# A change to a kernel

A Trainium2 kernel in raw Bass. Each change is traced through the code before it is run; then its result is given, and at the end why.

## The inputs

From the reference program:

~~~python
kernel_name = 'mk_prb_d1_jaxref_r2_8673b1'
~~~

The reference program's inputs, by name, type and shape:

~~~text
L0_attn_x: float32 [4, 4096, 512]
L0_attn_Wq: float32 [512, 512]
L0_attn_bq: float32 [512]
L0_attn_Wk: float32 [512, 512]
L0_attn_Wv: float32 [512, 512]
L0_attn_bv: float32 [512]
L0_attn_Wo: float32 [512, 512]
L0_attn_bo: float32 [512]
L0_attn_lna_w: float32 [512]
L0_attn_lnc_w: float32 [32]
L0_attn_lnd_w: float32 [32]
L0_attn_Wlq: float32 [32, 32]
L0_attn_blq: float32 [32]
L0_attn_Wlk: float32 [32, 32]
L0_attn_blk: float32 [32]
L0_attn_Wlv: float32 [32, 32]
L0_attn_blv: float32 [32]
L0_attn_temp: float32 []
L0_attn_threshold: float32 []
L0_attn_factor: float32 []
L0_ffn_Win: float32 [512, 64]
L0_ffn_bin_: float32 [64]
L0_ffn_W1: float32 [64, 16]
L0_ffn_b1: float32 [64, 16]
L0_ffn_W2: float32 [64, 16]
L0_ffn_b2: float32 [64]
L0_ffn_Wout: float32 [64, 512]
L0_ffn_bout: float32 [512]
~~~

## The kernel

This version passes the check below. Parts that the changes do not touch are left out, as marked.

~~~python
from contextlib import ExitStack
import concourse.bass as bass
from concourse import mybir
F32 = mybir.dt.float32
F32R = mybir.dt.float32r
ACT = mybir.ActivationFunctionType
ALU = mybir.AluOpType
AX = mybir.AxisListType
P = 128
RING = 6
AHEAD = 2
PLACES = 32
QD = 32
EPS = 1e-5
ROUNDS = 3
def residual_block(nc, x, Wq, bq, Wk, Wv, bv, Wo, bo, lna_w, lnc_w, lnd_w, Wlq, blq, Wlk, blk, Wlv, blv,
                   temp, threshold, factor, Win, bin_, W1, b1, W2, b2, Wout, bout, out):
    B, T, D = x.shape
    M, INNER = W1.shape
    HD = Wlq.shape[0]
    H = D // HD
    DC = D // P
    TPP = 8
    BLK = TPP // 2 * P
    QH = BLK // QD // 2
    PAIR = 2 * BLK
    N = B * T // PAIR
    MH = M // 2
    HG = P // MH
    HK = INNER // HG
    assert 2 * M == P and 2 * HK == TPP and D == 512 and N >= 7
    LT = H
    RW = B * LT
    CR = DC * RW
    hpc = P // HD
    H2 = H // 2
    assert 2 * RW == P
    SM = float(HD) ** -0.5
    QS = float(HD) ** -0.25
    NV = 5
    x_v = x.rearrange("b (n h p j) d -> (b n) h p (j d)", h=2, p=P, j=TPP // 2)
    out_v = out.rearrange("b (n h p j) d -> (b n) p h (j d)", h=2, p=P, j=TPP // 2)
    xq_v = x.rearrange("b (n u k) (i d) -> (b n) u i k d", u=4, k=QD * QH, d=P)
    pe, act, dve, pool, sp = nc.tensor, nc.scalar, nc.vector, nc.gpsimd, nc.sync
    flat = lambda t: t.rearrange("p a b -> p (a b)")
    col = lambda v: v.rearrange("(p o) -> p o", o=1)
    ctx = ExitStack()
    with ctx:
        ctx.enter_context(nc.allow_non_contiguous_dma(reason="small parameters"))
        def sb(name, shape, dt=F32):
            return ctx.enter_context(nc.sbuf_tensor(name, shape, dt))
        def ps(name, banks=1):
            return ctx.enter_context(nc.psum_tensor(name, [P, banks * 512], F32))
        def sem(name):
            return ctx.enter_context(nc.semaphore(name))
        x_sb = [sb(f"x{r}", [P, TPP * D]) for r in range(RING)]
        xq = [sb(f"xq{r}", [P, QH * P]) for r in range(3)]
        xT = sb("xT", [P, DC, BLK])
        xqT = sb("xqT", [P, BLK // QD, DC, QD])
        xT1 = xqT[:, :, :, :].rearrange("p t c a -> p (t c a)").rearrange("p (c n) -> p c n", c=DC)
        s_full = sb("s_full", [P, BLK])
        SH, SL = sb("SH", [P, BLK], F32R), sb("SL", [P, BLK], F32R)
        Hr = [[sb(f"H{a}{i}", [P, PAIR]) for i in range(n)] for a, n in enumerate((HK, 3))]
        G = [sb(f"G{r}", [P, BLK]) for r in range(2)]
        stats = sb("stats", [P, TPP, 6])
        dmean, m2, dm2, veps, rstd = (sb(n, [P, TPP]) for n in ("dmean", "m2", "dm2", "veps", "rstd"))
        rwide = sb("rwide", [P, TPP // 2, 2, M])
        ident = sb("ident", [P, P])
        spread = sb("spread", [P, 2, P], F32R)
        nhalf = sb("nhalf", [P, 16])
        win, winq = sb("win", [P, DC, M]), sb("winq", [P, DC, M])
        w1c, b1c, w2c, wb = (sb(n, [P, 2, HK]) for n in ("w1c", "b1c", "w2c", "wb"))
        binc = sb("binc", [P, 2])
        b2c = sb("b2c", [P, 1])
        w2s = sb("w2s", [P, 2, HK, MH])
        wout = sb("wout", [P, D])
# ... lines 77 to 79 left out
        T_ps, A_ps = TA_ps[:, 0:BLK], TA_ps[:, BLK:2 * BLK]
        xa, lna = Hr[0][1][0:RW, 0:D], Hr[0][1][0:RW, D:2 * D]
        row1 = Hr[0][0][:, 0:D]
        w_nat = [x_sb[3 + i // 2 * 2][:, (i % 2) * DC * D:(i % 2 + 1) * DC * D].rearrange("p (c i) -> p c i", c=DC) for i in range(4)]
        w_t = [t.rearrange("p (c o) -> p c o", c=DC) for t in
               (x_sb[4][:, 0:DC * D], x_sb[4][:, DC * D:2 * DC * D], sb("WvT", [P, DC * D])[:, :], sb("WoT", [P, DC * D])[:, :])]
        bqc, bvc, bqs = (sb(n, [P, DC]) for n in ("bqc", "bvc", "bqs"))
        scal = sb("scal", [P, 3])
        block4 = sb("block4", [P, P])
        cmask = sb("cmask", [P, RW])
        half2 = sb("half2", [P, 2])
        epsc = sb("epsc", [P, 1])
        mv = sb("mv", [RW, 8])
        ms = sb("ms", [RW, 16])
        xn_all = sb("xn", [P, D])
        xn = xn_all[0:RW, :]
        xnT = sb("xnT", [P, DC, RW])
        qkn = sb("qkn", [P, D])
        sq = sb("vn", [P, D])
        vn = sq[:, 0:D // 2]
        qT = sb("qT", [P, DC, RW])
        kT = sb("kT", [P, CR])
        vT = sb("vT", [P, DC, 2, RW])
        rep = sb("repw", [P, 3 * HD + NV])
        centre = sb("centre", [P, P])
# ... lines 105 to 116 left out
        kbd = over_v[:, 0:hpc * CR].rearrange("p (c h r) -> p c h r", c=DC, h=hpc)
        lg = over_v[:, hpc * CR:(hpc + 2) * CR].rearrange("p (h r) -> p h r", r=RW)
        AT = over_v[:, (hpc + 2) * CR:(hpc + 4) * CR].rearrange("p (a b) -> p a b", a=4)
        nat = qkn[:, 0:3 * P].rearrange("p (i d) -> p i d", i=3)
# ... lines 121 to 123 left out
        dsum = sb("dsum", [P, 8])
        att = vn
        banks = [o_ps[:, 0:D], o_ps[:, D:2 * D]]
        NB = len(banks)
        chunks = lambda t: t.rearrange("p (c r) -> p c r", c=DC)
        wide = lambda c: c.unsqueeze(2).to_broadcast([P, DC, RW])
        heads = lambda t: t.rearrange("p (h d) -> p h d", h=hpc)
        over8 = lambda t: t.unsqueeze(2).to_broadcast([P, H2, RW])
        ld = [[sem(f"ld{r}{h}") for h in range(2)] for r in range(RING)]
        ldp = [sem(f"ldp{r}") for r in range(RING)]
        ldq = [sem(f"ldq{r}") for r in range(3)]
        st = [[sem(f"st{r}{h}") for h in range(2)] for r in range(RING)]
        tr_done, ev_done, tq_done, sc_done = sem("tr_done"), sem("ev_done"), sem("tq_done"), sem("sc_done")
        bn_done, var_done, rstd_done = sem("bn_done"), sem("var_done"), sem("rstd_done")
        rb_done, R_done, s_done = sem("rb_done"), sem("R_done"), sem("s_done")
        sh_done, sl_done, rep_done = sem("sh_done"), sem("sl_done"), sem("rep_done")
        relu_done, g_done = sem("relu_done"), sem("g_done")
        g_made = sem("g_made")
        op_done, xc_done, add_done = sem("op_done"), sem("xc_done"), sem("add_done")
        (in_xa, in_lna, in_win, in_winq, in_wo2, in_rows, in_small, in_bq, in_scal, in_ffn) = (
            sem(f"in_{n}") for n in ("xa", "lna", "win", "winq", "wo2", "rows", "small", "bq", "scal", "ffn"))
        in_w = [sem(f"in_w{n}") for n in "qkvo"]
        pool_own, dve_own = sem("pool_own"), sem("dve_own")
        ident_made, masks_made, ln_var, ln_rstd = sem("ident_made"), sem("masks_made"), sem("ln_var"), sem("ln_rstd")
        wsum, win_centred, xn_made = sem("wsum"), sem("win_centred"), sem("xn_made")
        xnT_ps, xnT_made = sem("xnT_ps"), sem("xnT_made")
        turned, turn_dve, turn_act = sem("turned"), sem("turn_dve"), sem("turn_act")
        spread_made, relu_made, w2s_made, bias_made = (
            sem(n) for n in ("spread_made", "relu_made", "w2s_made", "bias_made"))
        qk_ps, qkn_made, v_ps, vn_made, qkT_ps, qkT_made, vT_ps, vT_made = (
            sem(n) for n in ("qk_ps", "qkn_made", "v_ps", "vn_made", "qkT_ps", "qkT_made", "vT_ps", "vT_made"))
        tile4_made, small_ps, nat_made, bd_ps, bd_made, bqk_ps, bqk_made, temp_in, temp_pow = (
            sem(n) for n in ("tile4_made", "small_ps", "nat_made", "bd_ps", "bd_made", "bqk_ps", "bqk_made", "temp_in", "temp_pow"))
        lin_ps, lin_made, kv_ps, kv_made, sq_made, var_ps, var_made, r_pow, vt_ps, vbd_made = (
            sem(n) for n in ("lin_ps", "lin_made", "kv_ps", "kv_made", "sq_made", "var_ps", "var_made", "r_pow", "vt_ps", "vbd_made"))
        rw_made, rw_ps, qs_made, lg_ps, max_made, sub_made, exp_made, prob_made, at_ps, at_made, ai_ps, ai_made = (
            sem(n) for n in ("rw_made", "rw_ps", "qs_made", "lg_ps", "max_made", "sub_made", "exp_made", "prob_made",
                             "at_ps", "at_made", "ai_ps", "ai_made"))
        norm_made, kbd_made = sem("norm_made"), sem("kbd_made")
        dif_made, abs_made, dif_ps, sel_made, att_ps, att_made, acc_done = (
            sem(n) for n in ("dif_made", "abs_made", "dif_ps", "sel_made", "att_ps", "att_made", "acc_done"))
        TILES = TPP // 2
        LAST = N - 1
        BY_PE = 2
        BIAS_ORDER = (0, 4, 1, 5, 2, 6, 3, 7)
        AT_PE = iter((
# ... lines 170 to 172 left out
        AT_ACT = iter((
            46, 46, 65, 65, 65, 69, 69, 71, 72, 72, 72, 104, 104, 106, 108, 128, 128, 132, 138, 142, 163, 164, 165,
            167, 170, 170, 192, 200, 206, 227, 228, 229, 231, 234, 234, 256, 264, 270, 290, 296,))
        AT_DVE = iter((
# ... lines 177 to 179 left out
        AT_POOL = iter((
            8, 8, 103, 128, 135, 167, 199, 231, 263,))
        def reach(steps, n, place):
            while steps and steps[0] <= PLACES * n + place:
                steps[0] = next(steps[1], 1 << 30)
        def has(n):
            return 0 <= n < N
        def by_tile(t, j):
            return t.rearrange("p (h j d) -> p h j d", h=2, d=D)[:, :, j, :]
        def by_part(t, i):
            return t.rearrange("p (h i d) -> p h i d", h=2, d=2 * D)[:, :, i, :]
        def out_part(n, i):
            return out_v[n, :, :, 2 * i * D:2 * (i + 1) * D]
        HALF = TPP // 2 * D
        def load(n, h):
            m = n
            if n == 3 and h == 0:
                sp.wait_ge(turned, 2 * DC)
            elif n == 4 and h == 0:
                sp.wait_ge(qk_ps, 1)
            elif n == 5 and h == 0:
                sp.wait_ge(turned, 4 * DC)
            sp.dma_start(x_sb[m][:, h * HALF:(h + 1) * HALF], x_v[n, h, :, :]).then_inc(ld[m][h], 16)
        def load_pair(n):
            m = n % RING
            for i in range(2):
                act.wait_ge(st[m][i], 16 * (n // RING))
            act.dma_start(x_sb[m][:, :].rearrange("p (h d) -> p h d", h=2), x_v[n, :, :, :].rearrange("h p d -> p h d")).then_inc(ldp[m], 16)
        def landed(n, h):
            return (ld[n][h], 16) if n < RING else (ldp[n % RING], 16 * (n // RING))
        def load_quads(k):
            r, n, h = k % 3, k // 2 + BY_PE, k % 2
            if k > 2:
                sp.wait_ge(tq_done, k - 2)
            for i in range(DC):
                sp.dma_start(xq[r][i * QD:(i + 1) * QD, :], xq_v[n, 2 + h, i, :, :]).then_inc(ldq[r], 16)
        def load_weight(i, w):
            sp.dma_start(w_nat[i], w.rearrange("(c p) i -> p c i", p=P)).then_inc(in_w[i], 16)
        def store(n, i):
            m = n % RING
            if n < N - 1:
                sp.wait_ge(add_done, TILES * n + 2 * (i + 1))
                sp.dma_start(out_part(n, i), by_part(x_sb[m][:, :], i)).then_inc(st[m][i], 16)
            else:
                for j in (2 * i, 2 * i + 1):
                    sp.wait_ge(add_done, TILES * n + j + 1)
                    sp.dma_start(out_v[n, :, :, j * D:(j + 1) * D], by_tile(x_sb[m][:, :], j)).then_inc(st[m][i], 16)
        def sp_program():
            sp.dma_start(win[:, :, :], Win.rearrange("(c p) m -> p c m", p=P)).then_inc(in_win, 16)
            load(0, 0)
            load(0, 1)
            load(1, 0)
            load(1, 1)
            sp.dma_start(bias_row[:, :], bout.partition_broadcast(P)).then_inc(in_rows, 16)
            sp.dma_start(row1, bo.partition_broadcast(P)).then_inc(in_rows, 16)
            load_weight(0, Wq)
            load_weight(1, Wk)
            load(2, 0)
            load(2, 1)
            load_weight(2, Wv)
            load_weight(3, Wo)
            load_quads(0)
            load_quads(1)
            sp.dma_start(wout[0:M, :], Wout).then_inc(in_wo2, 16)
            sp.dma_start(wout[M:P, :], Wout).then_inc(in_wo2, 16)
            for i, w in enumerate((Wlq, Wlk, Wlv)):
                sp.dma_start(small[:, i * HD:(i + 1) * HD], w).then_inc(in_small, 16)
            for i, v in enumerate((blq, blk, blv, lnc_w, lnd_w)):
                sp.dma_start(small[:, 3 * HD + i:3 * HD + i + 1], col(v)).then_inc(in_small, 16)
            sp.dma_start(bqc[:, :], bq.rearrange("(c p) -> p c", p=P)).then_inc(in_bq, 16)
            sp.dma_start(bvc[:, :], bv.rearrange("(c p) -> p c", p=P)).then_inc(in_bq, 16)
            for i, v in enumerate((temp, threshold, factor)):
                sp.dma_start(scal[:, i:i + 1], v.partition_broadcast(P)).then_inc(in_scal, 16)
            load(3, 0)
            load(3, 1)
            load_quads(2)
            load(4, 0)
            load(4, 1)
            load(5, 0)
            load(5, 1)
            for n in range(2, N + 3):
                if n > 2 and has(n + 1):
                    load_quads(2 * (n + 1 - BY_PE))
                if has(n - 3):
                    store(n - 3, 0)
                if has(n + 1):
                    load_quads(2 * (n + 1 - BY_PE) + 1)
                if has(n - 3):
                    store(n - 3, 1)
        def product_qk():
            pe.wait_ge(turn_dve, DC)
            pe.wait_ge(turn_act, DC)
            pe.wait_ge(xnT_made, 1)
            for ic in range(DC):
                for i in range(2):
                    mm = pe.matmul(A_ps[i * RW:(i + 1) * RW, :], xnT[:, ic, :], w_t[i][:, ic, :], start=(ic == 0), stop=(ic == DC - 1))
            mm.then_inc(qk_ps, 1)
        def pe_attention():
# ... lines 278 to 397 left out
        def groups(n):
            return DC * n + DC * min(n, BY_PE)
        def bank(n, g):
            return A_ps if n < BY_PE and g % 2 else T_ps
        def transpose(n, part):
            m = n % RING
            for g in (2 * part, 2 * part + 1) if n < BY_PE else (part,):
# ... lines 405 to 408 left out
                if free > 0:
                    pe.wait_ge(ev_done, free)
                for j in range(TILES):
                    col0 = b * HALF + j * D + c * P
# ... lines 413 to 437 left out
        def spread_rstd(n):
            pe.wait_ge(rstd_done, 2 * n + 2)
            if n > 1:
                pe.wait_ge(g_made, n - 1)
            for j in range(TILES):
                mm = pe.transpose(g_ps[:, j::TILES], rwide[:, j, :, :].rearrange("p b m -> p (b m)"), ident[:, :])
            mm.then_inc(rb_done, 1)
        def rep_banks(n, half):
            return TA_ps if n == LAST and half == 0 else rep_ps
        def replicate(n, half):
            if n == 0 and half == 0:
                pe.wait_ge(spread_made, 1)
            if half == 0:
                pe.wait_ge(sl_done, n + 1)
            if n == LAST:
                if half == 0:
                    pe.wait_ge(add_done, TILES * (N - 3) + 2)
                else:
                    pe.wait_ge(relu_done, TPP * n)
            elif TPP * n + HK * half > 0:
                pe.wait_ge(relu_done, TPP * n + HK * half)
            for part in (SH, SL):
                for b in range(2):
                    own = slice(b * M, (b + 1) * M)
                    mm = pe.matmul(rep_banks(n, half)[:, b * BLK:(b + 1) * BLK], spread[own, half, :], part[own, :], start=(part is SH), stop=(part is SL),
                                   tile_position=(b * M, 0))
            mm.then_inc(rep_done, 1)
        def sum_h(n, k):
            pe.wait_ge(relu_done, TPP * n + HK + k + 1)
            if k == 0:
                if n == 0:
                    pe.wait_ge(w2s_made, 1)
                if n == N - 1:
                    pe.wait_ge(g_made, n)
                else:
                    pe.wait_ge(R_done, n + 2)
            for half in range(2):
                for b in range(2):
                    at0 = b * M + half * MH
                    mm = pe.matmul(g_ps[at0:at0 + MH, :], w2s[:, half, k, :],
                                   Hr[half][k % len(Hr[half])][:, b * BLK:(b + 1) * BLK], start=(k == 0), stop=(k == HK - 1),
                                   tile_position=(0, at0))
            mm.then_inc(g_done, 1)
        def sum_banks(n, j):
            if (n, j) in ((N - 3, 1), (N - 2, 1), (N - 2, 3), (LAST, 2)):
                return TA_ps
            return rep_ps if (n, j) == (LAST, 1) else o_ps
        def project(n, j):
            if j == 0:
                if n == 0:
                    pe.wait_ge(in_wo2, 32)
                    pe.wait_ge(turn_dve, 2 * DC)
                    pe.wait_ge(turn_act, 2 * DC)
                pe.wait_ge(g_made, n + 1)
            if (n, j) == (N - 3, 1):
                pe.wait_ge(ev_done, groups(N))
                pe.wait_ge(att_made, 1)
            elif (n, j) == (N - 2, 1):
                pe.wait_ge(relu_done, TPP * LAST + HK)
            elif (n, j) == (LAST, 1):
                pe.wait_ge(relu_done, TPP * N)
            else:
                free = TILES * n + j - (1 if (n, j) in ((N - 3, 2), (N - 2, 2), (N - 2, 3), (LAST, 0)) else 2 if n == LAST else 0)
                if free > 0:
                    pe.wait_ge(add_done, free)
            for b in range(2):
                own = slice(b * M, (b + 1) * M)
                mm = pe.matmul(sum_banks(n, j)[:, b * D:(b + 1) * D], G[n % 2][own, j * P:(j + 1) * P], wout[own, :],
                               start=True, stop=True, tile_position=(b * M, 0))
            mm.then_inc(op_done, 1)
        def pe_program():
            pe.wait_ge(ident_made, 1)
            side = [-PLACES, pe_attention()]
            reach(side, -1, 0)
            for n in range(N):
                if has(n):
                    transpose(n, 0)
                reach(side, n, 0)
                if has(n - 3):
                    project(n - 3, 0)
                reach(side, n, 1)
                if has(n - 2):
                    replicate(n - 2, 1)
                reach(side, n, 2)
                if has(n):
# ... lines 523 to 527 left out
                if has(n - 3):
                    project(n - 3, 1)
                reach(side, n, 5)
                if has(n - 2):
                    sum_h(n - 2, 0)
                reach(side, n, 6)
                if has(n):
                    transpose(n, 2)
                reach(side, n, 7)
                if has(n - 3):
                    project(n - 3, 2)
                reach(side, n, 8)
                if has(n - 2):
                    sum_h(n - 2, 1)
                reach(side, n, 9)
                if has(n - 2):
                    sum_h(n - 2, 2)
                reach(side, n, 10)
                if has(n - 2):
                    sum_h(n - 2, 3)
                reach(side, n, 11)
                if has(n):
                    transpose(n, 3)
                reach(side, n, 12)
                if has(n - 1):
                    replicate(n - 1, 0)
                reach(side, n, 13)
                if has(n - 3):
                    project(n - 3, 3)
                reach(side, n, 14)
                if has(n):
                    s_product(n)
                reach(side, n, 15)
            replicate(N - 2, 1)
            spread_rstd(LAST)
            project(N - 3, 0)
            project(N - 3, 1)
            sum_h(N - 2, 0)
            project(N - 3, 2)
            sum_h(N - 2, 1)
            sum_h(N - 2, 2)
            project(N - 3, 3)
            replicate(LAST, 0)
            sum_h(N - 2, 3)
            replicate(LAST, 1)
            project(N - 2, 0)
            sum_h(LAST, 0)
            project(N - 2, 1)
            project(N - 2, 2)
            sum_h(LAST, 1)
            project(N - 2, 3)
            sum_h(LAST, 2)
            sum_h(LAST, 3)
            for j in range(TILES):
                project(LAST, j)
        def act_attention():
            yield next(AT_ACT)
            act.wait_ge(xnT_ps, 1)
            act.activation(flat(xnT[:, :, :]), A_ps[:, 0:CR], ACT.Copy).then_inc(xnT_made, 1)
            for u in range(1, 4 * DC, 2):
                i, ic = divmod(u, DC)
                yield next(AT_ACT)
                act.wait_ge(turned, u + 1)
                act.activation(w_t[i][:, ic, :], banks[u % NB], ACT.Copy).then_inc(turn_act, 1)
                if u == 2 * DC - 1:
                    yield next(AT_ACT)
                    act.wait_ge(qk_ps, 1)
                    act.activation(qkn[:, :], A_ps[:, :], ACT.Copy, scale=QS).then_inc(qkn_made, 1)
            yield next(AT_ACT)
            act.wait_ge(v_ps, 1)
            act.activation(vn, A_ps[:, 0:D // 2], ACT.Copy).then_inc(vn_made, 1)
            blkv = rep[:, 3 * HD + 1:3 * HD + 3]
            for it in range(ROUNDS):
# ... lines 601 to 610 left out
                act.activation(kT[:, :], A_ps[:, 0:CR], ACT.Identity, bias=blkv[:, 0:1])
                act.activation(vT[:, :, :, :], chunks(A_ps[:, CR:2 * CR]).unsqueeze(2).to_broadcast([P, DC, 2, RW]),
                               ACT.Identity, bias=blkv[:, 1:2]).then_inc(kv_made, 1)
                yield next(AT_ACT)
# ... lines 615 to 618 left out
                act.activation(sq[:, :].rearrange("p (g d) -> p g d", d=HD),
                               rstd16[:, :].unsqueeze(2).to_broadcast([P, 4 * hpc, HD]), ACT.Copy).then_inc(rw_made, 1)
                yield next(AT_ACT)
                act.wait_ge(vt_ps, it + 1)
# ... lines 623 to 636 left out
                act.wait_ge(at_ps, it + 1)
                act.activation(flat(AT[:, :, :]), A_ps[:, :], ACT.Copy).then_inc(at_made, 1)
            yield next(AT_ACT)
            act.wait_ge(dif_made, 1)
            act.activation(sq[:, CR:2 * CR], sq[:, 0:CR], ACT.Abs, accum_out=dsum[:, 0:1]).then_inc(abs_made, 1)
            yield next(AT_ACT)
            act.wait_ge(att_ps, 1)
            act.activation(att, A_ps[:, 0:D // 2], ACT.Copy).then_inc(att_made, 1)
        def evacuate(n, part):
            for g in (2 * part, 2 * part + 1) if n < BY_PE else (part,):
                b, c = divmod(g, DC)
                act.wait_ge(tr_done, groups(n) + g + 1)
                if n > 0:
                    act.wait_ge(sc_done, DC * (n - 1) + c + 1)
                act.activation((xT if b == 0 else xT1)[:, c, :], bank(n, g)[:, :], ACT.Copy).then_inc(ev_done, 1)
        def copy_rstd(n):
            act.wait_ge(rb_done, n + 1)
            if n > 0:
                act.wait_ge(sl_done, n)
            act.activation(s_full[:, :], g_ps[:, :], ACT.Copy).then_inc(R_done, 1)
        def s_high(n):
            act.wait_ge(s_done, n + 1)
            if n > 0:
                act.wait_ge(rep_done, 2 * n)
            act.activation(SH[:, :], s_full[:, :], ACT.Copy).then_inc(sh_done, 1)
        def relu(n, r):
            half, k = divmod(r, HK)
            if k == 0:
                if n == 0:
                    act.wait_ge(xn_made, 1)
                    act.wait_ge(relu_made, 1)
                    act.wait_ge(bias_made, 1)
                act.wait_ge(rep_done, 2 * n + half + 1)
            free = HK * (n - 1) + (k + 1 if half == 0 else (HK, k + 1, k + 1, HK + 1)[k])
            if free > 0:
                act.wait_ge(g_done, free)
            act.activation(Hr[half][k % len(Hr[half])][:, :], rep_banks(n, half)[:, :], ACT.Relu,
                           bias=b1c[:, half, k:k + 1], scale=w1c[:, half, k:k + 1]).then_inc(relu_done, 1)
        def evacuate_g(n):
            if n == 0:
                act.wait_ge(in_ffn, 16 * 12)
            act.wait_ge(g_done, HK * n + HK)
            act.activation(G[n % 2][:, :].rearrange("m (j p) -> m j p", j=TILES), g_ps[:, :].rearrange("m (p j) -> m j p", j=TILES), ACT.Identity, bias=b2c[:, 0:1]).then_inc(g_made, 1)
        def act_program():
            for b in range(B):
                act.dma_start(xa[b * LT:(b + 1) * LT, :], x[b, 0:LT, :]).then_inc(in_xa, 16)
            act.dma_start(lna, lna_w.partition_broadcast(RW)).then_inc(in_lna, 16)
            for i in range(DC):
                act.dma_start(winq[i * QD:(i + 1) * QD, :, :], Win.rearrange("(i j b) m -> i b j m", i=DC, b=QD)[i, :, :, :]).then_inc(in_winq, 16)
            side = [-PLACES, act_attention()]
            reach(side, -1, 0)
            for n in range(N):
                if has(n):
                    evacuate(n, 0)
                reach(side, n, 0)
                if has(n - 2):
                    relu(n - 2, 4)
                reach(side, n, 1)
                if has(n - 1):
# ... lines 696 to 709 left out
                if has(n - 1):
                    s_high(n - 1)
                if n + AHEAD >= RING and has(n + AHEAD):
                    load_pair(n + AHEAD)
                reach(side, n, 7)
# ... lines 715 to 730 left out
                    relu(n - 1, 2)
                reach(side, n, 13)
                if has(n - 1):
                    relu(n - 1, 3)
                reach(side, n, 14)
            relu(N - 2, 4)
            copy_rstd(LAST)
            relu(N - 2, 5)
            s_high(LAST)
            relu(N - 2, 6)
            relu(N - 2, 7)
            relu(LAST, 0)
            evacuate_g(N - 2)
            for r in range(1, TPP):
                relu(LAST, r)
            evacuate_g(LAST)
        def dve_attention():
            own = 0
            def tick(ins):
                nonlocal own
                own += 1
                ins.then_inc(dve_own, 1)
                return own
            yield next(AT_DVE)
            dve.wait_ge(ident_made, 2)
            v = tick(dve.tensor_tensor(isum[:, :], ident[:, 0:M], ident[:, M:P], ALU.add))
            dve.wait_ge(dve_own, v)
            v = tick(dve.tensor_tensor(istack[:, :], isum[:, 0:MH], isum[:, MH:M], ALU.add))
            for half in range(2):
                ins = dve.tensor_copy(spread[:, half, :].rearrange("p (g m) -> p g m", g=HG),
                                      isum[:, half * MH:(half + 1) * MH].unsqueeze(1).to_broadcast([P, HG, MH]))
            ins.then_inc(spread_made, 1)
# ... lines 763 to 767 left out
            for i, (src, dst) in enumerate(((xa, xn), (xn, xa))):
                yield next(AT_DVE)
                if i == 0:
                    dve.wait_ge(in_xa, 16 * B)
                else:
                    dve.wait_ge(dve_own, v)
                v = tick(dve.bn_stats(mv[:, 0:6], src))
                dve.wait_ge(dve_own, v)
                v = tick(dve.bn_aggr(ms[:, 0:2], mv[:, 0:6]))
                dve.wait_ge(dve_own, v)
                dve.tensor_scalar(ms[:, 2:3], ms[:, 1:2], EPS, None, ALU.add).then_inc(ln_var, 1)
                yield next(AT_DVE)
                dve.wait_ge(ln_rstd, i + 1)
# ... lines 781 to 786 left out
            dve.wait_ge(in_rows, 32)
            dve.tensor_tensor(bias_row[:, :], bias_row[:, :], row1, ALU.add).then_inc(bias_made, 1)
            yield next(AT_DVE)
            dve.wait_ge(in_ffn, 16 * 12)
            v = tick(dve.tensor_tensor(wb[:, :, :], w1c[:, :, :], binc[:, :].unsqueeze(2).to_broadcast([P, 2, HK]), ALU.mult))
            dve.wait_ge(dve_own, v)
            dve.tensor_tensor(b1c[:, :, :], wb[:, :, :], b1c[:, :, :], ALU.add).then_inc(relu_made, 1)
            dve.tensor_tensor(w2s[:, :, :, :].rearrange("p a k m -> p (a k) m"), istack.unsqueeze(1).to_broadcast([P, TPP, MH]),
                              w2c[:, :, :].rearrange("p a k -> p (a k)").unsqueeze(2).to_broadcast([P, TPP, MH]), ALU.mult).then_inc(w2s_made, 1)
            yield next(AT_DVE)
            dve.wait_ge(in_winq, 16 * DC)
# ... lines 798 to 821 left out
            dve.tensor_tensor(
                vT[:, :, 0, :].rearrange("p (f c) r -> p f c r", f=2), A_ps[:, 0:CR].rearrange("p (c f r) -> p f c r", f=2, r=RW),
                bvc[:, :].rearrange("p (f c) -> p f c", f=2).unsqueeze(3).to_broadcast([P, 2, DC // 2, RW]), ALU.add).then_inc(vT_made, 1)
            yield next(AT_DVE)
            dve.wait_ge(dve_own, vc)
# ... lines 827 to 848 left out
            dve.wait_ge(dve_own, v)
            dve.tensor_scalar(tt[:, 2, :], tt[:, 2, :], 1.0, None, ALU.add).then_inc(temp_in, 1)
            for it in range(ROUNDS):
                yield next(AT_DVE)
# ... lines 853 to 878 left out
                v = tick(dve.tensor_copy(ai[it], A_ps[:, 0:CR]))
                dve.tensor_tensor(flat(qT[:, :, :]), flat(qT[:, :, :]), A_ps[:, 0:CR], ALU.add).then_inc(ai_made, 1)
            yield next(AT_DVE)
            dve.wait_ge(dve_own, v)
# ... lines 883 to 894 left out
            dve.wait_ge(dve_own, v)
            dve.scalar_tensor_tensor(ai[1], ai[1], dsum[:, 3:4], ai[2], ALU.mult, ALU.add).then_inc(sel_made, 1)
        def add(n, j):
            m = n % RING
            dve.wait_ge(op_done, TILES * n + j + 1)
            dve.wait_ge(xc_done, TPP * n + 2 * j + 2)
            both = by_tile(x_sb[m][:, :], j)
            dve.tensor_tensor(both, both, sum_banks(n, j)[:, :].rearrange("p (h d) -> p h d", h=2), ALU.add).then_inc(add_done, 1)
        def turn_quads(n, h):
            if n < BY_PE:
                return
            k = 2 * (n - BY_PE) + h
            dve.wait_ge(ldq[k % 3], 16 * DC * (k // 3 + 1))
            if h == 0:
                dve.wait_ge(sc_done, DC * n)
            dve.transpose(xqT[:, h * QH:(h + 1) * QH, :, :].rearrange("p t c a -> p (t c a)"), xq[k % 3][:, :]).then_inc(tq_done, 1)
        def scale_s(n):
            dve.wait_ge(sc_done, 4 * n + 4)
            dve.wait_ge(R_done, n + 1)
            dve.tensor_tensor(s_full[:, :], s_ps[:, :], s_full[:, :], ALU.mult).then_inc(s_done, 1)
        def s_low(n):
            dve.wait_ge(sh_done, n + 1)
            if n > 0:
                dve.wait_ge(rep_done, 2 * n)
            dve.tensor_tensor(SL[:, :], s_full[:, :], SH[:, :].bitcast(F32), ALU.subtract).then_inc(sl_done, 1)
        def statistics(n, j):
            m = n % RING
            if j % 4 == 0:
                dve.wait_ge(*landed(n, j // 4))
            dve.bn_stats(stats[:, j, :], x_sb[m][:, j * D:(j + 1) * D]).then_inc(bn_done, 1)
        def variance(n):
            base = (TPP + 3) * n + TPP
            dve.wait_ge(bn_done, base)
            dve.tensor_tensor(dmean[:, :], stats[:, :, 1], stats[:, :, 4], ALU.subtract).then_inc(bn_done, 1)
            dve.scalar_tensor_tensor(m2[:, :], stats[:, :, 2], D * EPS, stats[:, :, 5], ALU.add, ALU.add).then_inc(bn_done, 1)
            dve.wait_ge(bn_done, base + 1)
            dve.scalar_tensor_tensor(dm2[:, :], dmean[:, :], 0.25, dmean[:, :], ALU.mult, ALU.mult).then_inc(bn_done, 1)
            dve.wait_ge(bn_done, base + 3)
            dve.scalar_tensor_tensor(veps[:, :], m2[:, :], 1.0 / D, dm2[:, :], ALU.mult, ALU.add).then_inc(var_done, 1)
        def dve_program():
            side = [-PLACES, dve_attention()]
# ... lines 936 to 938 left out
            for n in range(N):
# ... lines 940 to 942 left out
                if has(n - 3):
                    add(n - 3, 0)
                reach(side, n, 1)
                if has(n):
                    statistics(n, 2)
                reach(side, n, 2)
                if has(n - 3):
                    add(n - 3, 1)
                reach(side, n, 3)
                if has(n - 1):
# ... lines 953 to 957 left out
                if has(n - 3):
                    add(n - 3, 2)
                reach(side, n, 6)
                if has(n - 1):
# ... lines 962 to 981 left out
                if has(n - 3):
                    add(n - 3, 3)
                reach(side, n, 14)
                if has(n + 1):
                    statistics(n + 1, 0)
                reach(side, n, 15)
                if has(n + 1):
                    statistics(n + 1, 1)
                reach(side, n, 16)
            add(N - 3, 0)
            scale_s(LAST)
            add(N - 3, 1)
            s_low(LAST)
            add(N - 3, 2)
            add(N - 3, 3)
            for n in (N - 2, LAST):
                for j in range(TILES):
                    add(n, j)
        def pool_attention():
            for i in range(2):
                yield next(AT_POOL)
                pool.wait_ge(ln_var, i + 1)
                pool.tensor_tensor(ms[:, 3:4], ms[:, 2:3], nhalf[0:RW, 0:1], ALU.pow).then_inc(ln_rstd, 1)
            yield next(AT_POOL)
            pool.wait_ge(temp_in, 1)
            pool.tensor_tensor(tt[:, 3, :], tt[:, 2, :], nhalf[:, 0:ROUNDS], ALU.pow).then_inc(temp_pow, 1)
            for it in range(ROUNDS):
                yield next(AT_POOL)
                pool.wait_ge(var_made, it + 1)
                pool.tensor_tensor(rstd16[:, :], var16[:, :], nhalf[:, 0:4 * hpc], ALU.pow).then_inc(r_pow, 1)
                yield next(AT_POOL)
                pool.wait_ge(max_made, it + 1)
                pool.tensor_tensor(lg, lg, over8(red[:, 0, :]), ALU.subtract).then_inc(sub_made, 1)
        def inv_std(n):
            pool.wait_ge(var_done, n + 1)
            if n > 0:
                pool.wait_ge(rb_done, n)
            pool.tensor_tensor(rstd[:, :], veps[:, :], nhalf[:, 0:TPP], ALU.pow).then_inc(rstd_done, 1)
            pool.wait_ge(rstd_done, 2 * n + 1)
            pool.tensor_tensor(rwide[:, :, :, :], rstd[:, :].rearrange("p (b j) -> p j b", b=2).unsqueeze(3)
                               .to_broadcast([P, TPP // 2, 2, M]),
                               ones_d[:, :].rearrange("p (b m) -> p b m", b=2).unsqueeze(1).to_broadcast([P, TPP // 2, 2, M]),
                               ALU.mult).then_inc(rstd_done, 1)
        def add_bias(n, i):
            m, j = n % RING, BIAS_ORDER[i]
            if i == 0:
                if n == 0:
                    pool.wait_ge(bias_made, 1)
                pool.wait_ge(tr_done, groups(n + 1))
                pool.wait_ge(var_done, n + 1)
            c = slice(j * D, (j + 1) * D)
            pool.tensor_tensor(x_sb[m][:, c], x_sb[m][:, c], bias_row[:, :], ALU.add).then_inc(xc_done, 1)
        def pool_program():
            own = 0
            def tick(ins):
                nonlocal own
                own += 1
                ins.then_inc(pool_own, 1)
                return own
            v = tick(pool.memset(ident[:, :], 0.0))
            pool.wait_ge(pool_own, v)
            pool.affine_select(out=ident[:, :], in_=ident[:, :], compare_op=ALU.not_equal, fill=1.0,
                               base=0, pattern=[[-1, P]], channel_multiplier=1).then_inc(ident_made, 1)
            pool.memset(ones_d[:, :], 1.0).then_inc(ident_made, 1)
            pool.memset(nhalf[:, :], -0.5)
            pool.memset(epsc[:, :], EPS)
            for dst, src in ((w1c, W1), (b1c, b1), (w2c, W2)):
                for a in range(2):
# ... lines 1050 to 1058 left out
            def band(ap, width, groups, inner, fill):
                v = tick(pool.affine_select(out=ap, in_=ap, compare_op=ALU.is_ge, fill=fill, base=0,
                                            pattern=[[-width, groups], [0, inner]], channel_multiplier=1))
                pool.wait_ge(pool_own, v)
                return pool.affine_select(out=ap, in_=ap, compare_op=ALU.is_ge, fill=fill, base=width - 1,
                                          pattern=[[width, groups], [0, inner]], channel_multiplier=-1)
            band(block4[:, :].rearrange("p (g i) -> p g i", g=hpc), HD, hpc, HD, 0.0)
            band(half2[:, :].rearrange("p (g i) -> p g i", g=2), P // 2, 2, 1, 0.0)
            for f in range(2):
                ins = band(cmask[f * RW:(f + 1) * RW, :].rearrange("p (g i) -> p g i", g=B), LT, B, LT, -1e30)
            ins.then_inc(masks_made, 1)
            pool.wait_ge(masks_made, 1)
# ... lines 1071 to 1085 left out
                if has(n - 1):
                    add_bias(n - 1, 2)
                reach(side, n, 4)
                if has(n - 1):
                    add_bias(n - 1, 3)
                reach(side, n, 5)
                if has(n - 1):
                    add_bias(n - 1, 4)
                reach(side, n, 6)
                if has(n - 1):
                    add_bias(n - 1, 5)
                reach(side, n, 7)
                if has(n):
                    inv_std(n)
                reach(side, n, 8)
            add_bias(N - 2, 6)
            add_bias(N - 2, 7)
            for i in range(TPP):
                add_bias(LAST, i)
            pool.wait_ge(att_made, 1)
            for n in range(0, N, N // B):
                for h in range(2):
                    pool.wait_ge(st[n % RING][h], 16 * (n // RING + 1))
            for b in range(B):
                for f in range(2):
                    pool.dma_start(out[b, 0:LT, f * D // 2:(f + 1) * D // 2], att[f * RW + b * LT:f * RW + (b + 1) * LT, :],
                                   accum_op=ALU.add).then_inc(acc_done, 16)
            pool.wait_ge(acc_done, 2 * 16 * B)
            for m in range(RING):
                for h in range(2):
                    pool.wait_ge(st[m][h], 16 * (len(range(m, N, RING)) + (1 if m == (N - 1) % RING else 0)))
        sp_program()
        act_program()
        pe_program()
        dve_program()
        pool_program()
_INS = ['L0_attn_x', 'L0_attn_Wq', 'L0_attn_bq', 'L0_attn_Wk', 'L0_attn_Wv', 'L0_attn_bv', 'L0_attn_Wo', 'L0_attn_bo',
        'L0_attn_lna_w', 'L0_attn_lnc_w', 'L0_attn_lnd_w', 'L0_attn_Wlq', 'L0_attn_blq', 'L0_attn_Wlk', 'L0_attn_blk',
        'L0_attn_Wlv', 'L0_attn_blv', 'L0_attn_temp', 'L0_attn_threshold', 'L0_attn_factor',
        'L0_ffn_Win', 'L0_ffn_bin_', 'L0_ffn_W1', 'L0_ffn_b1', 'L0_ffn_W2', 'L0_ffn_b2', 'L0_ffn_Wout', 'L0_ffn_bout']
def kernel(**inputs):
    import numpy as _np
    import concourse.bacc as _bacc
# ... lines 1129 to 1132 left out
    for name in _INS:
        a = _np.ascontiguousarray(_np.atleast_1d(inputs[name]))
        arrays[f"in_{name}_dram"] = a
        args.append(nc.dram_tensor(f"in_{name}_dram", a.shape, _mybir.dt.from_np(a.dtype), kind="ExternalInput").ap())
    shape = inputs['L0_attn_x'].shape
    args.append(nc.dram_tensor("out_0_dram", shape, _mybir.dt.float32, kind="ExternalOutput").ap())
    residual_block(nc, *args)
    r = _run(nc, [arrays], core_ids=[0])
    return r.results[0]["out_0_dram"]
~~~

## The check

Each version is built for the chip and then run in the instruction-level simulator with its race detector on. The run must end, and the outputs must be finite and agree with the reference within bounds. A version can fail by a data race, a semaphore race, a deadlock, NaN or inf, wrong values, a read of memory that it has not written, or a refusal by the build. The simulator fills memory that was never written with NaN and refuses most reads of bytes that still belong to an earlier tile.

## Change 1, to the kernel above

~~~diff
--- before.py
+++ after.py
@@ -58,6 +58,7 @@
         xT = sb("xT", [P, DC, BLK])
         xqT = sb("xqT", [P, BLK // QD, DC, QD])
         xT1 = xqT[:, :, :, :].rearrange("p t c a -> p (t c a)").rearrange("p (c n) -> p c n", c=DC)
+        outs = [xT[:, 2 * i:2 * i + 2, :] for i in range(2)]
         s_full = sb("s_full", [P, BLK])
         SH, SL = sb("SH", [P, BLK], F32R), sb("SL", [P, BLK], F32R)
         Hr = [[sb(f"H{a}{i}", [P, PAIR]) for i in range(n)] for a, n in enumerate((HK, 3))]
@@ -140,6 +141,7 @@
         relu_done, g_done = sem("relu_done"), sem("g_done")
         g_made = sem("g_made")
         op_done, xc_done, add_done = sem("op_done"), sem("xc_done"), sem("add_done")
+        taken, taken_added = sem("taken"), sem("taken_added")
         (in_xa, in_lna, in_win, in_winq, in_wo2, in_rows, in_small, in_bq, in_scal, in_ffn) = (
             sem(f"in_{n}") for n in ("xa", "lna", "win", "winq", "wo2", "rows", "small", "bq", "scal", "ffn"))
         in_w = [sem(f"in_w{n}") for n in "qkvo"]
@@ -217,13 +219,16 @@
             sp.dma_start(w_nat[i], w.rearrange("(c p) i -> p c i", p=P)).then_inc(in_w[i], 16)
         def store(n, i):
             m = n % RING
-            if n < N - 1:
+            if n == LAST:
+                for j in (2 * i, 2 * i + 1):
+                    sp.wait_ge(add_done, TILES * n + j - 1)
+                    sp.dma_start(out_v[n, :, :, j * D:(j + 1) * D], by_tile(x_sb[m][:, :], j)).then_inc(st[m][i], 16)
+                return
+            if (n, i) == (N - 2, 1):
+                sp.wait_ge(taken_added, 2)
+            else:
                 sp.wait_ge(add_done, TILES * n + 2 * (i + 1))
-                sp.dma_start(out_part(n, i), by_part(x_sb[m][:, :], i)).then_inc(st[m][i], 16)
-            else:
-                for j in (2 * i, 2 * i + 1):
-                    sp.wait_ge(add_done, TILES * n + j + 1)
-                    sp.dma_start(out_v[n, :, :, j * D:(j + 1) * D], by_tile(x_sb[m][:, :], j)).then_inc(st[m][i], 16)
+            sp.dma_start(out_part(n, i), by_part(x_sb[m][:, :], i)).then_inc(st[m][i], 16)
         def sp_program():
             sp.dma_start(win[:, :, :], Win.rearrange("(c p) m -> p c m", p=P)).then_inc(in_win, 16)
             load(0, 0)
@@ -496,8 +501,10 @@
                 pe.wait_ge(relu_done, TPP * LAST + HK)
             elif (n, j) == (LAST, 1):
                 pe.wait_ge(relu_done, TPP * N)
+            elif (n, j) in ((LAST, 0), (LAST, 2)):
+                pe.wait_ge(taken, 1 + j // 2)
             else:
-                free = TILES * n + j - (1 if (n, j) in ((N - 3, 2), (N - 2, 2), (N - 2, 3), (LAST, 0)) else 2 if n == LAST else 0)
+                free = TILES * n + j - (1 if (n, j) in ((N - 3, 2), (N - 2, 2), (N - 2, 3)) else 4 if n == LAST else 0)
                 if free > 0:
                     pe.wait_ge(add_done, free)
             for b in range(2):
@@ -565,18 +572,18 @@
             sum_h(N - 2, 0)
             project(N - 3, 2)
             sum_h(N - 2, 1)
+            replicate(LAST, 0)
             sum_h(N - 2, 2)
-            project(N - 3, 3)
-            replicate(LAST, 0)
             sum_h(N - 2, 3)
             replicate(LAST, 1)
+            project(N - 3, 3)
             project(N - 2, 0)
+            project(N - 2, 1)
             sum_h(LAST, 0)
-            project(N - 2, 1)
             project(N - 2, 2)
             sum_h(LAST, 1)
+            sum_h(LAST, 2)
             project(N - 2, 3)
-            sum_h(LAST, 2)
             sum_h(LAST, 3)
             for j in range(TILES):
                 project(LAST, j)
@@ -677,6 +684,9 @@
                 act.wait_ge(in_ffn, 16 * 12)
             act.wait_ge(g_done, HK * n + HK)
             act.activation(G[n % 2][:, :].rearrange("m (j p) -> m j p", j=TILES), g_ps[:, :].rearrange("m (p j) -> m j p", j=TILES), ACT.Identity, bias=b2c[:, 0:1]).then_inc(g_made, 1)
+        def take_out(j):
+            act.wait_ge(op_done, TILES * (N - 2) + j + 1)
+            act.activation(outs[j - 2], sum_banks(N - 2, j)[:, :], ACT.Copy).then_inc(taken, 1)
         def act_program():
             for b in range(B):
                 act.dma_start(xa[b * LT:(b + 1) * LT, :], x[b, 0:LT, :]).then_inc(in_xa, 16)
@@ -743,7 +753,9 @@
             evacuate_g(N - 2)
             for r in range(1, TPP):
                 relu(LAST, r)
+            take_out(2)
             evacuate_g(LAST)
+            take_out(3)
         def dve_attention():
             own = 0
             def tick(ins):
@@ -994,9 +1006,10 @@
             s_low(LAST)
             add(N - 3, 2)
             add(N - 3, 3)
-            for n in (N - 2, LAST):
-                for j in range(TILES):
-                    add(n, j)
+            add(N - 2, 0)
+            add(N - 2, 1)
+            for j in range(TILES):
+                add(LAST, j)
         def pool_attention():
             for i in range(2):
                 yield next(AT_POOL)
@@ -1110,6 +1123,10 @@
                 for f in range(2):
                     pool.dma_start(out[b, 0:LT, f * D // 2:(f + 1) * D // 2], att[f * RW + b * LT:f * RW + (b + 1) * LT, :],
                                    accum_op=ALU.add).then_inc(acc_done, 16)
+            for j in (2, 3):
+                pool.wait_ge(taken, j - 1)
+                both = by_tile(x_sb[(N - 2) % RING][:, :], j)
+                pool.tensor_tensor(both, both, outs[j - 2], ALU.add).then_inc(taken_added, 1)
             pool.wait_ge(acc_done, 2 * 16 * B)
             for m in range(RING):
                 for h in range(2):
~~~

### Trace

1. The diff, hunk by hunk.
 - `outs`: two views of `xT`, [P,2,512] F32 each, `xT[:,0:2,:]` and `xT[:,2:4,:]`.
 - New semaphores `taken`, `taken_added`.
 - `store`: LAST waits `add_done` 4n+j-1; (N-2,1) waits `taken_added` 2.
 - `project`: (LAST,0) and (LAST,2) wait `taken` 1 and 2; (LAST,3) has offset 4.
 - PE tail: `replicate(LAST,0)`, `project(N-3,3)`, `project(N-2,1)`, `sum_h(LAST,2)` move.
 - ACT: `take_out(2)` and `take_out(3)` copy `o_ps` and `TA_ps` to `outs`.
 - DVE: `add(N-2,2)` and `add(N-2,3)` removed.
 - Pool: two `tensor_tensor` adds into `x_sb[(N-2)%RING]`, placed after the accumulating DMAs.

2. Sizes. `over8` gives [P,H2,RW] against `lg`, which has 2·CR/RW = 2·DC = 8 groups. So H2=8, H=16, HD=32, hpc=4, and RW=64 gives B=64/16=4. N is a multiple of 4. `AT_ACT` ends at 296, trip n=9 at place 8, so N is at least 10, hence at least 12. N=12 is used below: LAST=11, N-2=10, N-3=9.

3. `add_done` count. Tiles 0 to 9 give 40, (10,0) and (10,1) give 41 and 42, LAST j gives 43+j. `store(11,j)` waits 44+j-1=43+j, which matches. `store(10,0)` waits 42, which matches. `project(11,3)` waits 44+3-4=43, the add of (11,0), the last reader of `o_ps`. The counts close.

4. PSUM reuse. (9,3) goes to `o_ps`, waiting 39. (10,0) goes to `o_ps`, waiting 40. (10,1) goes to `TA_ps`, waiting `relu_done` 92, so relus (11,0..3) have read it. (10,2) goes to `o_ps`, waiting 41. (10,3) goes to `TA_ps`, waiting 42, the add of (10,1). (11,0) goes to `o_ps` after `taken` 1. (11,1) goes to `rep_ps` after `relu_done` 96. (11,2) goes to `TA_ps` after `taken` 2. Moved `replicate(11,0)` writes `TA_ps` after `add_done` 38, the add of (9,1). Each overwrite follows its reader, with no bank conflict.

5. Can the new PE order lock? `replicate(11,0)` needs `sl_done` 12. `s_low(LAST)` needs `s_high(LAST)`, which sits before relu (10,6) on ACT, and needs `add(9,1)`, whose project is already issued. `sum_h(10,2)` and `sum_h(10,3)` need relus (10,6) and (10,7). Relu (10,7) needs `g_done` 41, from `sum_h(10,0)`. `replicate(11,1)` needs `relu_done` 88. `project(10,1)` needs relus (11,0..3), and the largest free count among them is 44, `sum_h(10,3)`, earlier on PE. Relu (11,7) needs 45, `sum_h(11,0)`, which needs only relu (11,4). `take_out(2)` needs `op_done` 43, available before `sum_h(11,1)`. `evacuate_g(11)` needs `sum_h(11,3)`, which depends on neither take. No cycle there.

6. Does Pool lock against SP? Before its new adds Pool waits on `st` for n in 0, 3, 6, 9. `store(10,1)` waits for Pool, but store 9 precedes it on SP and needs only `add_done` 40. For N=16 the last such n is 12, below 14. It closes for B=4.

7. `outs` overlays `xT`. Its last readers are matmuls of the last tile (`s_product` is left out), placed in the PE loop before the tail. `take_out` waits on `op_done` from a tail matmul, and the Trainium skill's TensorE page states that matmuls start and complete in program order. The overlay write is ordered. The later Pool read is ordered by `taken`. ACT reading PSUM is legal, and Pool sees only SBUF. ACT's output is [P,2,512] and its input [P,1024]: 1024 elements each, 3-D against 2-D. The printed lines do not show whether the builder minds, and the Trainium skill does not say.

8. `G`. `evacuate_g(11)` writes G[1], last read by `project(9,3)`, now later on PE but still before `sum_h(11,3)`. `g_done` 48 covers it.

9. The Pool adds read and write `both`, tiles j and j+4 of `x_sb[4]`. Who wrote those bytes? `add_bias(10,i)` on Pool, in `BIAS_ORDER` (0,4,1,5,2,6,3,7). i=4,5 write tiles 2 and 6; i=6,7 write tiles 3 and 7. The removed DVE adds held `dve.wait_ge(xc_done, TPP*n+2*j+2)`, that is 86 and 88. The new Pool adds wait only on `taken`. Is the earlier Pool write known to be complete?

10. For j=2: `inv_std(11)` is issued after `add_bias(10,5)` and waits on its own `rstd_done` 2n+1. That observes a Pool completion after i=4,5, so tiles 2 and 6 are covered.

11. For j=3: `add_bias(10,6)` and `add_bias(10,7)` come after the loop, hence after that wait. `taken` 2 follows `op_done` 44 and `add_done` 42, whose adds require `xc_done` 82 and 84 only; values 87 and 88 are not in the chain. The store waits reach tile 9, needing `xc_done` 80. `add_bias(11,0)` waits on `tr_done` and `var_done`, neither of which follows `xc_done` 87. `acc_done` is awaited after the new adds. The DVE waits for 90 and above belong to `add(11,j)`, which nothing before the new Pool add observes. So no semaphore path orders the write of tiles 3 and 7 before their read and rewrite.

12. Does Pool's queue supply that order? Each core serves its own partitions, and the Trainium skill's GPSIMD page gives stale reads for partitions written by a different core; here partitions match, so silicon values would probably be right. The check also has a race detector, however. This kernel waits on Pool's own completion even for same-partition reuse: `v = tick(pool.memset(ident...))` then `pool.wait_ge(pool_own, v)`, the same inside `band`, and `pool.wait_ge(rstd_done, 2 * n + 1)` in every `inv_std`. That pattern indicates that program order on Pool is not accepted as completion. Eight bias adds lie between, yet none carries a wait that sees i=6,7.

13. After the adds, `store(10,1)` waits `taken_added` 2, which covers both adds and, by chain, ACT's copies. The final `st` counts are unchanged: m=4 still receives its stores. Nothing else opens.

14. Forecast: counts, banks, overlay and lock order close. What stays open is the Pool add for j=3 against `add_bias(N-2,6)` and `add_bias(N-2,7)`, same bytes, with the removed `xc_done` wait not replaced. It holds on every schedule of semaphores. The expected first failure is a reported data race on `x_sb`; the remaining doubt is whether the detector takes Pool's same-queue order as enough.

Verdict before the run: it fails with a data race (chance of passing: 38 in 100).

### Result

The version failed with a data race.

~~~text
RaceCondition: Single-core race (core 0)
READ(x2) without proper synchronization with prior op WRITE(x2) which is Pool instruction #193, but this READ is only synchronized with Pool instructions through #192.
Prior Instruction I-3777 :  PL TensorTensor out=[dt.float32@x2_set+1536:[[4096, 128], [1, 512]]] in=[dt.float32@x2_set+1536:[[4096, 128], [1, 512]], dt.float32@bias_row_set:[[512, 128], [1, 512]]] op=AluOpType.add  update:S[xc_done]++1
Current Instruction I-3809 :  PL TensorTensor wait:S[taken]>=2 out=[dt.float32@x2_set+1536:[[4096, 128], [2048, 2], [1, 512]]] in=[dt.float32@x2_set+1536:[[4096, 128], [2048, 2], [1, 512]], dt.float32@xT_set+1024:[[2048, 128], [1, 1024]]] op=AluOpType.add  update:S[taken_added]++1
~~~

## Trying a fix

Step 11 found this fault. The read of x2+1536 (I-3809, `taken` >= 2) is tile 3 of `x_sb[(N - 2) % RING]`; the prior write I-3777, Pool #193, is `add_bias(N - 2, 6)`. Sight stops at #192. The repair restores the removed `xc_done` wait before each Pool add.

~~~diff
--- before.py
+++ after.py
@@ -1125,4 +1125,5 @@
                                    accum_op=ALU.add).then_inc(acc_done, 16)
             for j in (2, 3):
+                pool.wait_ge(xc_done, TPP * (N - 2) + 2 * j + 2)
                 pool.wait_ge(taken, j - 1)
                 both = by_tile(x_sb[(N - 2) % RING][:, :], j)
~~~

The thresholds 8(N-2)+6 and 8(N-2)+8 count the bias adds of tiles 2 and 6, then 3 and 7. Those adds precede the wait on Pool, so it cannot lock. Increments of `add_bias(LAST, i)` come later on the same engine, after the counted ones. PSUM reuse and store counts close. The remaining risk is a fault in the rearranged tail that the first one hid. Chance of passing: 88 in 100.

The patched version passed the check.

The run confirms that the race is gone and that the check finds no second fault behind it; the patched version was not run on a chip. The patch cures the fault and gives up no part of the change. It was not tested which of its two waits is needed: by step 10 the one for j=2 repeats order already present. One `xc_done` wait for 8(N-2)+8 before the loop would also do.

## Why change 1 failed

The rule, from the message, is that Pool program order does not count as completion: a Pool operation that reads what an earlier one wrote needs a wait that sees that write or an explicit drain between the two. Before the change, `dve.wait_ge(xc_done, TPP * n + 2 * j + 2)` in `add` gave it.

On a chip harm is unlikely: both operands start at partition 0 over 128 partitions, so each Q7 core rereads what it wrote itself. Not run on a chip.

The trace in hindsight. Step 11 decided it, with step 12 supplying the checker's rule.

Step 9, "`x_sb[4]`", and step 13, "m=4", are false: the message says `x2`. With B=4 that fits N=16, where (N-2)%6 = 2, not the assumed 12. Step 9's "86 and 88" become 118 and 120. Step 11's "82 and 84", "80", "87 and 88" and "90" become 114 and 116, 104 (`store(12, 1)`), 119 and 120, and 122; the argument is unchanged. The tile numbers and counts in steps 3 to 8 rest on the same assumed N=12, as does step 11's "tile 9" (tile 12 for N=16); they shift with N, and the order they describe does not.

Step 5's "needs only relu (11,4)" is too narrow: `sum_h(LAST, 0)` also waits `g_made` for `evacuate_g(N - 2)`, which precedes that relu on ACT, so there is still no cycle.

The result settles step 12's doubt: same-queue Pool order is not accepted. It agrees with step 10, since the j=2 add was not reported. Step 7 rested on left-out `s_product`, and the patched version's pass bears its overlay out; its 3-D against 2-D shape doubt closes too, as the build succeeded.

To carry over. When an add is moved from DVE to Pool, keep the order that each of its waits gave, including the order after Pool's own earlier write to the same bytes. Either the wait itself or another chain of waits that already sees that write will do.
